# A change to a kernel

A Trainium2 kernel in raw Bass. Each change is traced through the code before it is run; then its result is given, and at the end why.

## The inputs

From the reference program:

~~~python
kernel_name = 'mk_gps_d1_gnn_r8_894e48'
~~~

The reference program's inputs, by name, type and shape:

~~~text
x: float32 [12500, 256]
src: int32 [212500]
dst: int32 [212500]
L0_gnn_W_gcn: float32 [256, 256]
L0_gnn_b_gcn: float32 [256]
L0_gnn_W_V: float32 [256, 256]
L0_mix_w_qkv: float32 [1536, 256]
L0_mix_w_out: float32 [256, 512]
L0_mix_b_out: float32 [256]
L0_ffn_sW1: float32 [256, 256]
L0_ffn_sb1: float32 [256]
L0_ffn_sW2: float32 [256, 128]
L0_ffn_sb2: float32 [128]
L0_ffn_sW3: float32 [128, 256]
L0_ffn_sb3: float32 [256]
L0_ffn_eW1: float32 [4, 256, 128]
L0_ffn_eb1: float32 [4, 128]
L0_ffn_eW2: float32 [4, 128, 64]
L0_ffn_eb2: float32 [4, 64]
L0_ffn_eW3: float32 [4, 64, 256]
L0_ffn_eb3: float32 [4, 256]
L0_ffn_gW: float32 [256, 4]
L0_ffn_gb: float32 [4]
~~~

## The kernel

This version passes the check below. Parts that the changes do not touch are left out, as marked.

~~~python
import math
from contextlib import ExitStack
import concourse.bass as bass
import numpy as np
from concourse import mybir
from concourse.bass import ds
F32, BF16, I32 = mybir.dt.float32, mybir.dt.bfloat16, mybir.dt.int32
ALU = mybir.AluOpType
ACT = mybir.ActivationFunctionType
AX = mybir.AxisListType.X
N, E = 12500, 212500
P = 128
NT = -(-N // P)
NPAD = NT * P
LAST = N - (NT - 1) * P
D = 256
K = 7
GE = K * P
NG = E // GE
TAILT = -(-(E - NG * GE) // P)
ET = NG * K + TAILT
W = 64
ZN = NPAD + W
HEADS, DH = 8, 64
INNER = HEADS * DH
NP = NT // 2
CH = 7
NCH = NT // CH
GP1 = NT
GPP = 3
NPL = (NG - GP1) // GPP
EPS_LN = 1e-5
EPS_NRM = 1e-12
BETA = 0.1
R9 = 3 * 3 * 5
LB = 8
WH = -(-W // LB) + 1
DA = -(-NPAD // (LB * P))
BG = 3
NB = NG // BG
NCA = 12
T_ACT = 3
NWEIGHTS = 18
def wait(e, sem, value):
    if isinstance(value, int) and value <= 0:
        return
    e.wait_ge(sem, value)
def build(nc, x, src_t, dst_t, dst_rows, w_kvT, w_q, w_oT, w_V, w_gcn, b_gcn, b_out, sW1, eW1, sW2, eW2,
          sW3, eW3, gW, gb, h_bias, o_bias, c_ident, c_iota, c_rank, c_limit, c_pick, c_parts, c_low, c_trash, out):
    table = nc.dram_tensor("table", (NPAD, 3 * D), BF16, kind="Internal").ap()
    zsum = nc.dram_tensor("zsum", (NPAD + P, D), F32, kind="Internal").ap()
    ctx = ExitStack()
    with ctx:
        def sb(name, shape, dt=F32):
            return ctx.enter_context(nc.sbuf_tensor(name, shape, dt))
        def sem(name):
            return ctx.enter_context(nc.semaphore(name))
        zT = sb("zT", [P, 2, ZN])
        G = sb("G", [P, 2 * K, 3 * D], BF16)
# ... lines 60 to 162 left out
        pb = [ctx.enter_context(nc.psum_tensor(f"bank{i}", [P, 512], F32)) for i in range(8)]
        AGG = [pb[s][:, 0:2 * W].rearrange("p (c w) -> p c w", c=2) for s in range(2)]
        S = {n: sem("s_" + n) for n in (
# ... lines 166 to 170 left out
            "rs stand_v stand_p stand_s xf0 xf1 xf2 xf3 xfpad tf ttr ttf ag p12 vv ssq rr y st nb u tru ut gates lg eg gap ed w5 wt wtc "
            "h1 h1e wb h2 h2e h2w pout oo st0 st1 "
            "g_idx g_gat g_e g_ch g_sum g_copy g_sc g_zero g_clear g_ztr g_zld g_zcp g_oh g_ab g_dps").split()}
        def stand(e):
            e.sem_inc(S[{"Pool": "stand_p", "SP": "stand_s"}.get(e.engine.name, "stand_v")], 1)
        def first_columns(of, engine, most):
            return nc.values_load_multi_w_load_instructions(
                of, [engine], min_val=0, max_val=most,
                skip_runtime_bounds_check_because="destinations are nodes, and the table ends past them")[1]
        def sp_group_idx(sp, g, it, s, k=K):
            wait(sp, S[f"gat{s}"], it * (16 * K))
            stand(sp)
            sp.dma_start(idx[:, s, 0:k], src_t[:, ds(g * K, k)]).then_inc(S[f"idx{s}"], 16)
# ... lines 184 to 191 left out
        def dve_onehot(dve, g, s, k=K):
            wait(dve, S["agg"], g - 1)
            nc.vector.tensor_tensor(oh[:, s, 0:k, :],
                                    dloc[:, ds(g * K, k)].unsqueeze(2).to_broadcast([P, k, W]),
                                    iota_w[:, :].unsqueeze(1).to_broadcast([P, k, W]),
                                    ALU.is_equal).then_inc(S["oh"], 1)
        def pe_group(pe, g, it, s, k=K):
            pe.wait_ge(S[f"gat{s}"], it * (16 * K) + 16 * k)
            pe.wait_ge(S["oh"], g + 1)
            wait(pe, S["acc"], g - 1)
            for j in range(k):
                for part in range(3):
                    for c in range(2):
                        o_ = part * D + c * P
                        last = nc.tensor.matmul(AGG[s][:, c, :], G[:, s * K + j, o_:o_ + P], oh[:, s, j, :],
                                                start=(j == 0 and part == 0 and c == 0),
                                                stop=(j == k - 1 and part == 2 and c == 1),
                                                skip_group_check=True)
            last.then_inc(S["agg"], 1)
        def dve_group_add(dve, g, s):
            dve.wait_ge(S["agg"], g + 1)
            wait(dve, S["acc"], g)
            b, = first_columns(base_i[0:1, ds(g, 1)], mybir.EngineType.DVE, NPAD)
            win = zT[:, :, ds(b, W)]
            nc.vector.tensor_tensor(win, win, AGG[s], ALU.add).then_inc(S["acc"], 1)
        def dve_polish(dve, v, guess, tmp, to, sem_, at_):
            V = nc.vector
# ... lines 219 to 224 left out
        KPS = (2, 7)
        def sp_kv_x(sp, i, s, last=False):
            wait(sp, S["td"], 2 * i - 2)
            stand(sp)
            if last:
                sp.wait_ge(S["xkpad"], 1)
            rows = LAST if last else P
            sp.dma_start(xk[0:rows, s, :], x[ds(i * P, rows), :]).then_inc(S[f"xk{s}"], 16)
        def act_kv_scale(act, i, it, s):
            act.wait_ge(S[f"xk{s}"], it * 16 + 16)
            wait(act, S["hth"], i - 1)
            nc.scalar.activation(tk[:, s, :], xk[:, s, :], ACT.Identity, scale=c_[:, ds(i, 1)],
                                 bias=cb[:, ds(i, 1)]).then_inc(S["td"], 1)
            nc.scalar.activation(dk[:, s, :], xk[:, s, :], ACT.Identity, scale=cD[:, ds(i, 1)],
                                 bias=cbD[:, ds(i, 1)]).then_inc(S["td"], 1)
        def pe_kv_transpose(pe, i, s):
            pe.wait_ge(S["td"], 2 * i + 2)
            wait(pe, S["tt"], i)
            for c in range(2):
                last = nc.tensor.transpose(pb[6][:, c * P:c * P + P],
                                           tk[:, s, c * P:c * P + P], ident[:, :])
            last.then_inc(S["tr"], 1)
        def act_kv_transposed(act, i, s):
            act.wait_ge(S["tr"], i + 1)
            wait(act, S["v_ps"], i - 1)
            nc.scalar.activation(ttk[:, s, :, :], pb[6][:, 0:256].rearrange(
                "p (c n) -> p c n", c=2), ACT.Copy).then_inc(S["tt"], 1)
# ... lines 252 to 272 left out
        def act_kv_norm(act, i):
            act.wait_ge(S["chain_kv"], 7 * i + 3)
            nc.scalar.activation(kn, pr, ACT.Ln).then_inc(S["kn"], 1)
            act.wait_ge(S["kn"], 2 * i + 1)
            nc.scalar.activation(kr, kn, ACT.Exp, scale=-0.5).then_inc(S["kn"], 1)
# ... lines 278 to 302 left out
        def pe_hth(pe, i, s):
            nc.tensor.matmul(pb[5][:, 0:256], tk[:, s, 0:P], dk[:, s, :], start=False, stop=False,
                             skip_group_check=True)
            nc.tensor.matmul(pb[5][:, 256:384], tk[:, s, P:D], dk[:, s, P:D], start=False, stop=False,
                             skip_group_check=True).then_inc(S["hth"], 1)
        def sp_mid(sp):
            sp.dma_start(wv_m, w_V.rearrange("(c p) n -> p c n", p=P)).then_inc(S["mid_w"], 16)
            sp.dma_start(wq_m, w_q.rearrange("(h p) n -> p h n", p=P)).then_inc(S["mid_w"], 16)
            sp.dma_start(wo_m, w_oT.rearrange("(h p) n -> p h n", p=P)).then_inc(S["mid_w"], 16)
# ... lines 312 to 368 left out
        def act_a_scale(act, j, it, s):
            wait(act, S["ttr"], 2 * j)
            for t in range(2):
                act.wait_ge(S[f"xf{2 * s + t}"], it * 16 + 16)
                nc.scalar.activation(tf[:, t, :], xf[:, 2 * s + t, :], ACT.Identity,
                                     scale=c_[:, ds(2 * j + t, 1)],
                                     bias=cb[:, ds(2 * j + t, 1)]).then_inc(S["tf"], 1)
        def pe_a_transpose(pe, j):
            for t in range(2):
                pe.wait_ge(S["tf"], 2 * j + t + 1)
                wait(pe, S["vv"], 4 * j)
                for c in range(2):
                    last = nc.tensor.transpose(pb[2][:, t * 256 + c * P:t * 256 + c * P + P],
                                               tf[:, t, c * P:c * P + P], ident[:, :])
                last.then_inc(S["ttr"], 1)
        def act_a_transposed(act, j):
            wait(act, S["p12"], 2 * j)
            for t in range(2):
                act.wait_ge(S["ttr"], 2 * j + 2)
                nc.scalar.activation(ttf[:, t, :], pb[2][:, t * 256:t * 256 + 256],
                                     ACT.Copy).then_inc(S["ttf"], 1)
# ... lines 390 to 398 left out
        def pe_a(pe, j, t):
# ... lines 400 to 408 left out
            last.then_inc(S["p12"], 1)
        def dve_a_v(dve, j):
            for t in range(2):
                n = 2 * j + t
                dve.wait_ge(S["p12"], 2 * j + 2)
                wait(dve, S["rr"], 2 * j)
                nc.vector.scalar_tensor_tensor(vv[:, t, :], bB[:, :], dsq[:, ds(n, 1)], pb[2][:, t * D:t * D + D],
                                               ALU.mult, ALU.add).then_inc(S["vv"], 1)
                dve.wait_ge(S["vv"], 2 * n + 1)
                nc.vector.scalar_tensor_tensor(vv[:, t, :], pb[3 + t][:, 0:D], deg[:, ds(n, 1)], vv[:, t, :],
                                               ALU.mult, ALU.add).then_inc(S["vv"], 1)
# ... lines 420 to 429 left out
        NCOLS = 24
        NST = 12
# ... lines 432 to 461 left out
        def dve_a_y3(dve, j):
            dve.wait_ge(S["rs"], 4 * j + 4)
            wait(dve, S["u"], 2 * j)
            dve_polish(dve, vr, rs1, nt_, rstd, S["st"], NST * j + 9)
            nc.vector.scalar_tensor_tensor(nb_, mvf[:, :, 0], -1.0, rstd, ALU.mult, ALU.mult).then_inc(S["nb"], 1)
        def act_a_norm1(act, j):
            act.wait_ge(S["st"], NST * j + 1)
            nc.scalar.activation(rs0, lo, ACT.Ln, scale=2.0 ** 20).then_inc(S["rs"], 1)
            act.wait_ge(S["rs"], 4 * j + 1)
            nc.scalar.activation(rs0, rs0, ACT.Exp, scale=-0.5, bias=lnb[:, :]).then_inc(S["rs"], 1)
        def act_a_norm2(act, j):
            act.wait_ge(S["st"], NST * j + 9)
            nc.scalar.activation(rs1, vr, ACT.Ln).then_inc(S["rs"], 1)
            act.wait_ge(S["rs"], 4 * j + 3)
            nc.scalar.activation(rs1, rs1, ACT.Exp, scale=-0.5).then_inc(S["rs"], 1)
        def act_a_u(act, j, s):
            wait(act, S["tru"], j)
            act.wait_ge(S["nb"], j + 1)
            for t in range(2):
                nc.scalar.activation(uu[:, t, :], yy[:, s, t, :], ACT.Identity, scale=rstd[:, t:t + 1],
                                     bias=nb_[:, t:t + 1]).then_inc(S["u"], 1)
        def pe_b_transpose(pe, j):
            pe.wait_ge(S["u"], 2 * j + 2)
            wait(pe, S["h2w"], 2 * j)
            for t in range(2):
                for c in range(2):
                    last = nc.tensor.transpose(pb[5][:, c * 256 + t * P:c * 256 + t * P + P],
                                               uu[:, t, c * P:c * P + P], ident[:, :])
            last.then_inc(S["tru"], 1)
        def act_b_transposed(act, j):
            act.wait_ge(S["tru"], j + 1)
            wait(act, S["h1"], 6 * j)
            nc.scalar.activation(uT, pb[5][:, :].rearrange("p (c n) -> p c n", c=2),
                                 ACT.Copy).then_inc(S["ut"], 1)
        H1PS = [pb[b][:, h * 256:h * 256 + 256] for b in (6, 7, 6) for h in range(2)]
        H2PS = [pb[7][:, 0:256], pb[7][:, 256:512], pb[6][:, 0:256]]
        WBPS = [pb[5][:, 0:256], pb[5][:, 256:512]]
        OPS = [pb[7][:, 0:256], pb[7][:, 256:512]]
        GPS = pb[5][:, 0:8].rearrange("p (t e) -> p t e", t=2)
        WTPS = pb[5][0:R9, 0:256]
        def pe_b_gates(pe, j):
            pe.wait_ge(S["ut"], j + 1)
            for t in range(2):
                for c in range(2):
                    last = nc.tensor.matmul(GPS[:, t, :], uT[:, c, t * P:t * P + P], gw[:, c, :],
                                            start=(c == 0), stop=(c == 1))
            last.then_inc(S["gates"], 1)
        def pe_b_first(pe, j, ms):
            for m in ms:
                if m == 0:
                    wait(pe, S["oo"], 2 * j)
                if m == 4:
                    pe.wait_ge(S["h1e"], 6 * j + 2)
                for c in range(2):
                    last = nc.tensor.matmul(H1PS[m], w1[:, c, m, :], uT[:, c, :],
                                            start=(c == 0), stop=(c == 1))
                last.then_inc(S["h1"], 1)
        def act_b_first(act, j, ms):
            for m in ms:
                act.wait_ge(S["h1"], 6 * j + m // 2 * 2 + 2)
                if m == 0:
                    wait(act, S["h2"], 3 * j)
                nc.scalar.activation(h1[:, m, :], H1PS[m], ACT.Relu, bias=hb[:, m:m + 1]).then_inc(S["h1e"], 1)
        NGATE = 21
        def dve_b_gate1(dve, j):
            ga = S["gap"]
            dve.wait_ge(S["gates"], j + 1)
            nc.vector.tensor_tensor(lg, GPS, gbB[:, :].rearrange("p (t e) -> p t e", t=2),
                                    ALU.add).then_inc(ga, 1)
            dve.wait_ge(ga, NGATE * j + 1)
            nc.vector.tensor_reduce(v2[0], lg, AX, ALU.max).then_inc(ga, 1)
            dve.wait_ge(ga, NGATE * j + 2)
            nc.vector.tensor_tensor(lg, lg, v2[0].unsqueeze(2).to_broadcast([P, 2, 4]),
                                    ALU.subtract).then_inc(ga, 1)
        def act_b_gate1(act, j):
            act.wait_ge(S["gap"], NGATE * j + 3)
            nc.scalar.activation(e_g, lg, ACT.Exp).then_inc(S["eg"], 1)
        def dve_b_gate2(dve, j):
            ga = S["gap"]
            n = [3]
            def chain(ins):
                ins.then_inc(ga, 1)
                n[0] += 1
                dve.wait_ge(ga, NGATE * j + n[0])
            V = nc.vector
            rk = rank[:, :].rearrange("p (t e) -> p t e", t=2)
            def bc(v):
                return v.unsqueeze(2).to_broadcast([P, 2, 4])
            dve.wait_ge(S["eg"], j + 1)
            chain(V.tensor_reduce(v2[1], e_g, AX, ALU.add))
            chain(V.reciprocal(v2[2], v2[1]))
            chain(V.tensor_tensor(gt, e_g, bc(v2[2]), ALU.mult))
            chain(V.tensor_reduce(v2[3], gt, AX, ALU.max))
            chain(V.tensor_tensor(t8, gt, bc(v2[3]), ALU.is_equal))
            chain(V.tensor_tensor(t8, t8, rk, ALU.mult))
            chain(V.tensor_reduce(v2[4], t8, AX, ALU.max))
            chain(V.tensor_tensor(o1, rk, bc(v2[4]), ALU.is_equal))
            chain(V.scalar_tensor_tensor(g2, o1, -4.0, gt, ALU.mult, ALU.add))
            chain(V.tensor_reduce(v2[5], g2, AX, ALU.max))
            V.tensor_tensor(v2[7], v2[5], v2[3], ALU.subtract).then_inc(S["lg"], 1)
            chain(V.tensor_tensor(t8, g2, bc(v2[5]), ALU.is_equal))
            chain(V.tensor_tensor(t8, t8, rk, ALU.mult))
            chain(V.tensor_reduce(v2[6], t8, AX, ALU.max))
            chain(V.tensor_tensor(o2, rk, bc(v2[6]), ALU.is_equal))
            assert n[0] == NGATE - 4
        def act_b_gate2(act, j):
            act.wait_ge(S["lg"], j + 1)
            nc.scalar.activation(v2[8], v2[7], ACT.Exp).then_inc(S["ed"], 1)
        def dve_b_gate3(dve, j):
            ga = S["gap"]
            V = nc.vector
            def bc(v):
                return v.unsqueeze(2).to_broadcast([P, 2, 4])
            dve.wait_ge(S["ed"], j + 1)
            V.tensor_scalar(v2[11], v2[8], 1.0, None, ALU.add).then_inc(ga, 1)
            dve.wait_ge(ga, NGATE * j + NGATE - 3)
            V.reciprocal(v2[9], v2[11]).then_inc(ga, 1)
            dve.wait_ge(ga, NGATE * j + NGATE - 2)
            V.tensor_tensor(o1, o1, bc(v2[9]), ALU.mult).then_inc(ga, 1)
            V.tensor_tensor(v2[10], v2[8], v2[9], ALU.mult).then_inc(ga, 1)
            dve.wait_ge(ga, NGATE * j + NGATE)
            V.tensor_tensor(o2, o2, bc(v2[10]), ALU.mult).then_inc(S["w5"], 1)
            dve.wait_ge(S["w5"], 6 * j + 1)
            V.tensor_tensor(w5[:, :, 0:4], o1, o2, ALU.add).then_inc(S["w5"], 1)
            dve.wait_ge(S["w5"], 6 * j + 2)
            wait(dve, S["wt"], j)
            def thrice(v):
                return v.unsqueeze(2).to_broadcast([P, 2, 3, 5])
            V.tensor_copy(w9[:, :, 0], thrice(w5)).then_inc(S["w5"], 1)
            dve.wait_ge(S["w5"], 6 * j + 3)
            V.tensor_tensor(w5r, w5, w9[:, :, 0, 0], ALU.subtract).then_inc(S["w5"], 1)
            dve.wait_ge(S["w5"], 6 * j + 4)
            V.tensor_copy(w9[:, :, 1], thrice(w5r)).then_inc(S["w5"], 1)
            dve.wait_ge(S["w5"], 6 * j + 5)
            V.tensor_tensor(w9[:, :, 2], thrice(w5r), w9[:, :, 1], ALU.subtract).then_inc(S["w5"], 1)
        def pe_b_weights(pe, j):
            pe.wait_ge(S["w5"], 6 * j + 6)
            for t in range(2):
                last = nc.tensor.matmul(WTPS[:, t * P:t * P + P], w9[:, t].rearrange("p i j e -> p (i j e)"),
                                        ident_b[:, :], start=True, stop=True)
            last.then_inc(S["wt"], 1)
        def dve_b_weights(dve, j):
            dve.wait_ge(S["wt"], j + 1)
            wait(dve, S["pout"], 2 * j)
            nc.vector.tensor_copy(wT[0:R9, :], WTPS).then_inc(S["wtc"], 1)
        def pe_b_second(pe, j):
            pe.wait_ge(S["wtc"], j + 1)
            pe.wait_ge(S["h1e"], 6 * j + 6)
            for r in range(2):
                last = nc.tensor.matmul(WBPS[r], pick_b[:, r, :], wT[0:R9, :], start=True, stop=True)
            last.then_inc(S["wb"], 1)
            for c in range(2):
                last = nc.tensor.matmul(H2PS[0], w2s[:, c, :], h1[:, c, :], start=(c == 0), stop=(c == 1))
            last.then_inc(S["h2"], 1)
            for r in range(2):
                for e in range(2):
                    last = nc.tensor.matmul(H2PS[1 + r][e * 64:e * 64 + 64, :], w2e[:, 2 * r + e, :],
                                            h1[:, 2 + 2 * r + e, :], start=True, stop=True)
                last.then_inc(S["h2"], 1)
        def act_b_second(act, j):
            wait(act, S["pout"], 2 * j)
            for m in range(3):
                act.wait_ge(S["h2"], 3 * j + max(m, 1) + 1)
                nc.scalar.activation(h2[:, m, :], H2PS[m], ACT.Relu, bias=hb[:, 6 + m:7 + m]).then_inc(S["h2e"], 1)
        def dve_b_second(dve, j):
            dve.wait_ge(S["wb"], j + 1)
            for r in range(2):
                dve.wait_ge(S["h2e"], 3 * j + 2 + r)
                nc.vector.tensor_tensor(h2[:, 1 + r, :], h2[:, 1 + r, :], WBPS[r], ALU.mult).then_inc(S["h2w"], 1)
        def pe_b_out(pe, j):
            pe.wait_ge(S["h2e"], 3 * j + 3)
            pe.wait_ge(S["h2w"], 2 * j + 2)
            for t in range(2):
                o_ = t * P
                nc.tensor.matmul(OPS[t], h2[:, 0, o_:o_ + P], w3[:, 0, :], start=True, stop=False)
                nc.tensor.matmul(OPS[t], wT[0:R9, o_:o_ + P], ob9[:, :], start=False, stop=False)
                for r in range(2):
                    last = nc.tensor.matmul(OPS[t], h2[:, 1 + r, o_:o_ + P], w3[:, 1 + r, :],
                                            start=False, stop=(r == 1))
                last.then_inc(S["pout"], 1)
        def dve_b_out(dve, j, it, s):
            wait(dve, S[f"st{s}"], it * 32)
            for t in range(2):
                dve.wait_ge(S["pout"], 2 * j + 2)
                nc.vector.tensor_tensor(oo[:, s, t, :], yy[:, s, t, :], OPS[t], ALU.add).then_inc(S["oo"], 1)
        def sp_b_out(sp, j, s, last=False):
            for t in range(2):
                sp.wait_ge(S["oo"], 2 * j + t + 1)
                stand(sp)
                rows = LAST if last and t == 1 else P
                sp.dma_start(out[ds((2 * j + t) * P, rows), :], oo[0:rows, s, t, :]).then_inc(S[f"st{s}"], 16)
        g_row_i = arena[:, 5400:5528].bitcast(I32)
        g_row, g_cmp = arena[:, 5528:5656], arena[:, 5656:5784]
        g_eq = arena[:, 5784:5848].bitcast(BF16)
        g_sum, g_z = arena[:, 5848:6104], arena[:, 6104:6360]
        g_dst, g_cnt, g_tgt = arena[:, 6360:6361], arena[:, 6361:6362], arena[:, 6362:6363]
        g_tgt_i = arena[:, 6363:6364].bitcast(I32)
        trash, low = arena[:, 6364:6365], arena[:, 6400:6528]
        free = zflat[:, 18000:18000 + 4 * ET]
        g_hi_i, g_lo_i = free[:, 0:ET].bitcast(I32), free[:, ET:2 * ET].bitcast(I32)
        g_hi, g_lo = free[:, 2 * ET:3 * ET], free[:, 3 * ET:4 * ET]
        GD = 11
        g_oha = G[:, 0:4, :].rearrange("p k f -> p (k f)")[:, 0:GD * P].rearrange("p (k n) -> p k n", k=GD)
        g_ohb = G[:, 4:8, :].rearrange("p k f -> p (k f)")[:, 0:GD * P].rearrange("p (k n) -> p k n", k=GD)
        deg_dram = nc.dram_tensor("deg_dram", (1, DA * P * LB), F32, kind="Internal").ap()
        def tiles_in_pairs(engine, step):
            step(0, 0, 0)
            step(1, 0, 1)
            with engine.Fori(1, NP - 1) as it:
                step(it * 2, it, 0)
                step(it * 2 + 1, it, 1)
            step(NT - 2, NP - 1, 0)
            step(NT - 1, NP - 1, 1)
        def pairs_with_groups(engine, step):
            step(0, 0, 0)
            step(1, 0, 1)
            with engine.Fori(1, NPL // 2 - 1) as it:
                step(it * 2, it, 0)
                step(it * 2 + 1, it, 1)
            step(NPL - 2, NPL // 2 - 1, 0)
            step(NPL - 1, NPL // 2 - 1, 1)
        def pairs_alone(engine, step):
            step(0, 0, 0)
            step(1, 0, 1)
            with engine.Fori(1, NP // 2 - 1) as it:
                step(it * 2, it, 0)
                step(it * 2 + 1, it, 1)
            for j in range(NP - 3, NP):
                step(j, j // 2, j % 2)
        def group_at(j, it, s, n):
            return j * GPP + (GP1 + n), it * GPP + (GP1 + GPP * s + n) // 2, (GPP * s + n) % 2
        def choose(engine, fast, general):
            engine.wait_ge(S["flag"], 1)
            f = engine.value_load(flag_i[0:1, 0:1], min_val=0, max_val=1)
            with engine.If(f == 0):
                fast()
            with engine.Else():
                general()
        NSPLIT = 6
        def constant(i, value):
            return isinstance(i, int) and i == value
        block = ctx.enter_context(nc.Block())
        a_var, a_gd, a_gs, a_gn, a_di, a_sd, a_rn, a_m, a_t = (
            arena[:, 8700 + 100 * k:8700 + 100 * k + NT] for k in range(9))
        @block.sync
        def _(sp):
            sp.dma_start(dst_i, dst_t).then_inc(S["dst"], 16)
            for to, of in ((lim, c_limit), (ident[:, :], c_ident), (iota[:, :], c_iota.to_broadcast([P, P])),
                           (rank[:, :], c_rank.to_broadcast([P, 8]))):
                sp.dma_start(to, of).then_inc(S["const"], 16)
            def load_chunk(c, it, s):
                wait(sp, S[f"xuse{s}"], it)
                stand(sp)
                sp.dma_start(xc[:, s, :, :], x[ds(c * (CH * P), CH * P), :].rearrange(
                    "(k p) d -> p k d", p=P)).then_inc(S[f"xin{s}"], 16)
            def reload_chunk(c, s):
                if constant(c, 0) or constant(c, 1):
                    sp.wait_ge(S[f"xuse{s}"], NCH // 2)
                else:
                    sp.wait_ge(S["t_ra"], c * T_ACT - T_ACT)
                    sp.wait_ge(S["t_rp"], c * (CH - T_ACT) - (CH - T_ACT))
                stand(sp)
                if constant(c, NCH - 1):
                    load_last()
                else:
                    sp.dma_start(xc[:, s, :, :], x[ds(c * (CH * P), CH * P), :].rearrange(
                        "(k p) d -> p k d", p=P)).then_inc(S[f"xin{s}"], 16)
            def load_last():
                c = NCH - 1
                sp.dma_start(xc[:, 1, 0:CH - 1, :], x[c * CH * P:c * CH * P + (CH - 1) * P, :].rearrange(
                    "(k p) d -> p k d", p=P)).then_inc(S["xin1"], 16)
                sp.dma_start(xc[0:LAST, 1, CH - 1, :], x[(NT - 1) * P:N, :]).then_inc(S["xin_last"], 16)
            load_chunk(0, 0, 0)
            load_chunk(1, 0, 1)
            with sp.Fori(1, NCH // 2 - 1) as it:
                load_chunk(it * 2, it, 0)
                load_chunk(it * 2 + 1, it, 1)
            load_chunk(NCH - 2, NCH // 2 - 1, 0)
            sp.wait_ge(S["xpad"], 1)
            load_last()
            loads = ((wkv[:, :, :], w_kvT.rearrange("(c p) n -> p c n", p=P)),
                     (wg[:, :, :], w_gcn.rearrange("(c p) n -> p c n", p=P)),
                     (bB[:, :], b_gcn.to_broadcast([P, D])), (boB[:, :], b_out.to_broadcast([P, D])),
                     (gbB[:, 0:4], gb.to_broadcast([P, 4])), (gbB[:, 4:8], gb.to_broadcast([P, 4])),
                     (hb[:, :], h_bias), (ob[:, :], o_bias), (pick[:, :, :], c_pick), (parts[:, :], c_parts),
# ... lines 747 to 756 left out
            def degrees():
                sp.wait_ge(S["deg_q"], 1)
                sp.dma_start(deg_dram.rearrange("o (a p l) -> (o p) a l", p=P, l=LB),
                             deg_q.rearrange("p (a l) -> p a l", l=LB)).then_inc(S["deg_row"], 16)
                sp.wait_ge(S["deg_row"], 16)
                sp.dma_start(deg_98, deg_dram[:, 0:NPAD].rearrange("o (n p) -> (o n) p", p=P)).then_inc(
                    S["deg_98"], 16)
            choose(sp, degrees, lambda: sp.nop())
            def store_chunk(c, s):
                sp.wait_ge(S["t_lo"], c + 1)
                stand(sp)
                sp.dma_start(table[ds(c * (CH * P), CH * P), :].rearrange("(k p) f -> p k f", p=P),
                             tb[:, s, :, :]).then_inc(S[f"t_out{s}"], 16)
# ... lines 770 to 781 left out
            def load_kv(i, s):
                if not constant(i, NT - 2) and not constant(i, NT - 1):
                    sp_kv_x(sp, i + 2, s, constant(i, NT - 3))
            def pairs_end(j):
                if j + 2 < NP:
                    sp_a(sp, j + 2, j % 2, j + 2 == NP - 1)
                sp_b_out(sp, j - 1, (j - 1) % 2)
# ... lines 789 to 792 left out
                def step(i, it, s):
                    load_kv(i, s)
                    sp_group_idx(sp, i + 2, it + 1, s)
# ... lines 796 to 806 left out
                def pair(j, it, s):
                    sp_a(sp, j + 2, s)
                    for n in range(GPP):
                        g, turn, slot = group_at(j, it, s, n)
                        sp_group_idx(sp, g + 2, turn + 1, slot)
                        if n == 0 and not constant(j, 0):
                            sp_b_out(sp, j - 1, 1 - s)
# ... lines 814 to 836 left out
                def tile(i):
                    wait(sp, S["g_sc"], i * 16)
                    stand(sp)
                    sp.dma_start(idx[:, 0, 0:1], src_t[:, ds(i, 1)], allow_slow_non_contiguous=True).then_inc(S["g_idx"], 16)
                    sp.dma_start(idx[:, 0, 1:2], dst_t[:, ds(i, 1)], allow_slow_non_contiguous=True).then_inc(S["g_idx"], 16)
                    sp.dma_start(g_row_i, dst_rows[ds(i, 1), :].to_broadcast([P, P])).then_inc(S["g_idx"], 16)
# ... lines 843 to 846 left out
                def back(n):
                    wait(sp, S["g_ztr"], n)
                    stand(sp)
                    sp.dma_start(g_z, zsum[ds(n * P, P), :]).then_inc(S["g_zld"], 16)
# ... lines 851 to 947 left out
        def _(act):
            def sums(c, it, s):
                n = [0]
                def step(ins):
                    ins.then_inc(S["ast"], 1)
                    n[0] += 1
                def settle():
                    act.wait_ge(S["ast"], c * (2 * CH + 3) + n[0])
# ... lines 956 to 978 left out
            def t_first(c, it, s):
                act.wait_ge(S["t_ra"], c * T_ACT + T_ACT)
                act.wait_ge(S["t_rp"], c * (CH - T_ACT) + (CH - T_ACT))
                wait(act, S[f"t_out{s}"], it * 16)
                nc.scalar.activation(tb[:, s, :, 0:D], tc[:, s, :, :], ACT.Copy).then_inc(S["t_hi"], 1)
            def t_second(c, s):
                act.wait_ge(S["t_r1"], c + 1)
                nc.scalar.activation(tb[:, s, :, D:2 * D], rc, ACT.Copy).then_inc(S["t_mid"], 1)
# ... lines 987 to 992 left out
            def guess(v, to, scale=1.0, bias=0.0):
                nc.scalar.activation(to, v, ACT.Ln, scale=scale).then_inc(S["colg"], 1)
                n[0] += 1
                act.wait_ge(S["colg"], n[0])
                nc.scalar.activation(to, to, ACT.Exp, scale=-0.5, bias=bias).then_inc(S["colg"], 1)
                n[0] += 1
# ... lines 999 to 1022 left out
            def kv(i, it, s):
                if not constant(i, NT - 1):
                    act_kv_transposed(act, i + 1, 1 - s)
                act_kv(act, i, s)
                if not (constant(i, NT - 1) or constant(i, NT - 2)):
                    act_kv_scale(act, i + 2, it + 1, s)
                act_kv_norm(act, i)
# ... lines 1030 to 1038 left out
            def pair(j, it, s):
                more = not constant(j, NP - 1)
                act_b_transposed(act, j)
                act_b_gate1(act, j)
                if more and not constant(j, NP - 2):
                    act_a_scale(act, j + 2, it + 1, s)
                act_b_gate2(act, j)
                act_b_first(act, j, (0, 1, 2, 3))
                if more:
                    act_a_relu(act, j + 1)
                act_b_first(act, j, (4, 5))
                if more:
                    act_a_norm1(act, j + 1)
                act_b_second(act, j)
                if more:
                    if not constant(j, NP - 2):
                        act_a_transposed(act, j + 2)
# ... lines 1056 to 1065 left out
            def fast():
                keys()
                pairs_with_groups(act, pair)
                for j in range(NPL, NP):
                    pair(j, j // 2, j % 2)
            def general():
                keys()
                pairs_alone(act, pair)
            choose(act, fast, general)
        @block.vector
        def _(dve):
            V = nc.vector
            def chain(signal):
                n = [0]
                def run(ins):
                    ins.then_inc(S[signal], 1)
                    n[0] += 1
                    dve.wait_ge(S[signal], n[0])
                return run
# ... lines 1085 to 1135 left out
                def counted(b, s, n=BG):
                    dve.wait_ge(S["deg_ps"], b + 1)
                    for k in range(BG):
                        wait(dve, S[f"deg_add{k}"], b - 1)
                    V.tensor_copy(counts[:, s, 0:n * WH], pb[s][0:LB, 0:n * WH]).then_inc(S["deg_cp"], 1)
# ... lines 1141 to 1167 left out
                def onehots(i):
                    wait(dve, S["g_dps"], i)
                    for of, to, n in ((g_hi, g_oha, NT), (g_lo, g_ohb, P)):
                        V.tensor_tensor(to[:, :, 0:n], of[:, ds(i * GD, GD)].unsqueeze(2).to_broadcast([P, GD, n]),
                                        iota[:, 0:n].unsqueeze(1).to_broadcast([P, GD, n]),
                                        ALU.is_equal).then_inc(S["g_oh"], 1)
                onehots(0)
                with dve.Fori(1, ET // GD) as i:
                    onehots(i)
            choose(dve, degrees_onehots, degrees_general)
            def stats(c):
                s, n = c % 2, (c - NCA + 1) * CH
                dve.wait_ge(S[f"xin{s}"], c // 2 * 16 + 16)
                for k in range(CH):
                    V.bn_stats(bns[:, k, :], xc[:, s, k, :]).then_inc(S["bn"], 1)
                dve.wait_ge(S["bn"], n)
                stand(dve)
                for k in range(CH):
                    V.bn_aggr(bna[:, k, :], bns[:, k, :]).then_inc(S["bna"], 1)
                dve.wait_ge(S["bna"], n)
                V.tensor_copy(stat[:, c * CH:(c + 1) * CH, :], bna[:, :, :]).then_inc(S[f"xuse{s}"], 1)
                dve.wait_ge(S[f"xuse{s}"], c // 2 + 1)
            dve.wait_ge(S["xuse1"], NCH // 2 - 1)
            V.memset(xc[:, 1, CH - 1, :], 0.0).then_inc(S["xpad"], 1)
            for c in range(NCA, NCH):
                if c == NCH - 1:
                    dve.wait_ge(S["xin_last"], 16)
                stats(c)
            dve.wait_ge(S["ast"], NCA * (2 * CH + 3))
            dve.wait_ge(S["weights"], 16 * NWEIGHTS)
            wh = wkv[:, :, :].rearrange("p c (h d) -> p (c h) d", d=DH)
            step = chain("wcent")
            step(V.tensor_reduce(wmean, wh, AX, ALU.add))
            step(V.tensor_scalar(wmean, wmean, 1.0 / DH, None, ALU.mult))
            step(V.tensor_tensor(wh, wh, wmean.unsqueeze(2).to_broadcast([P, 32, DH]), ALU.subtract))
            mean, var = stat[:, :, 0], stat[:, :, 1]
            n = [0]
            def step(ins):
                ins.then_inc(S["cols"], 1)
                n[0] += 1
                dve.wait_ge(S["cols"], n[0])
            def polish(v, guess, to):
                dve_polish(dve, v, guess, a_t, to, S["cols"], n[0])
                n[0] += 3
            step(V.tensor_scalar(a_var, var, EPS_LN, None, ALU.add))
            dve.wait_ge(S["colg"], 2)
            polish(a_var, a_gs, a_sd)
            step(V.tensor_tensor(a_t, var, a_sd, ALU.mult))
            step(V.scalar_tensor_tensor(a_t, a_t, float(D), a_sd, ALU.mult, ALU.mult))
            step(V.tensor_scalar(a_m, a_t, EPS_NRM ** 2, None, ALU.max))
            dve.wait_ge(S["colg"], 4)
            polish(a_m, a_gn, a_rn)
            step(V.tensor_tensor(a_m, a_m, a_rn, ALU.mult))
            choose(dve, degrees_collect, lambda: dve.nop())
            dve.wait_ge(S["deg_t"], 2)
            V.tensor_scalar(deg[:, :], pb[6][:, 0:NT], 1.0, None, ALU.add).then_inc(S["deg_c"], 1)
            dve.wait_ge(S["deg_c"], 1)
            dve.wait_ge(S["colg"], 6)
            polish(deg[:, :], a_gd, a_di)
            step(V.tensor_tensor(dsq[:, :], deg[:, :], a_di, ALU.mult))
            step(V.tensor_tensor(q[:, :], a_m, dsq[:, :], ALU.mult))
            step(V.tensor_tensor(q2[:, :], q[:, :], q[:, :], ALU.mult))
            step(V.tensor_scalar(q264[:, :], q2[:, :], 1.0 / DH, None, ALU.mult))
            step(V.tensor_scalar(tiny2[:, :], deg[:, :], EPS_NRM ** 2, None, ALU.mult))
            step(V.tensor_tensor(a_t, a_sd, a_rn, ALU.mult))
            step(V.tensor_tensor(c_[:, :], a_t, a_di, ALU.mult))
            step(V.scalar_tensor_tensor(cb[:, :], mean, -1.0, c_[:, :], ALU.mult, ALU.mult))
            step(V.tensor_tensor(cD[:, :], c_[:, :], deg[:, :], ALU.mult))
            step(V.tensor_tensor(cbD[:, :], cb[:, :], deg[:, :], ALU.mult))
            assert n[0] == NCOLS, n[0]
            def rest(c, s):
                dve.wait_ge(S["t_hi"], c + 1)
                wait(dve, S["t_lo"], c)
                V.tensor_tensor(rc, tc[:, s, :, :], tb[:, s, :, 0:D], ALU.subtract).then_inc(S["t_r1"], 1)
            def third(c, s):
                dve.wait_ge(S["t_mid"], c + 1)
                V.tensor_tensor(tb[:, s, :, 2 * D:3 * D], rc, tb[:, s, :, D:2 * D],
                                ALU.subtract).then_inc(S["t_lo"], 1)
            rest(0, 0)
            third(0, 0)
            rest(1, 1)
            third(1, 1)
            with dve.Fori(1, NCH // 2) as it:
                for s in range(2):
                    rest(it * 2 + s, s)
                    third(it * 2 + s, s)
            dve.wait_ge(S["t_lo"], NCH)
            def clear():
                V.memset(bd, 0.0).then_inc(S["zero_l"], 1)
                step = chain("split")
                part = ks[0:R9, 0, 0:P].bitcast(BF16)
                step(V.tensor_copy(ident_b[:, :], ident[:, :]))
                step(V.tensor_copy(pick_b[:, :, :], pick[:, :, :]))
                for i in range(3):
                    step(V.tensor_copy(part, ob[:, :]))
                    if i == 0:
                        step(V.tensor_scalar(ob9[:, :], part, parts[:, 0:1], None, ALU.mult))
                    else:
                        step(V.scalar_tensor_tensor(ob9[:, :], part, parts[:, i:i + 1], ob9[:, :], ALU.mult, ALU.add))
                    if i < 2:
                        step(V.tensor_tensor(ob[:, :], ob[:, :], part, ALU.subtract))
                dve.wait_ge(S["zclear"], NCH)
            def pad_kv(i):
                if constant(i, NT - 3):
                    dve.wait_ge(S["td"], 2 * (NT - 2))
                    V.memset(xk[:, 1, :], 0.0).then_inc(S["xkpad"], 1)
            def pad_a(j):
                if constant(j, NP - 3):
                    dve.wait_ge(S["y"], 6 * (NP - 2))
                    V.memset(xf[:, 1, :], 0.0).then_inc(S["xfpad"], 1)
            def pairs_begin(groups):
                dve_a_sum(dve, 0, groups)
                dve_a_v(dve, 0)
                dve_a_y1(dve, 0, 0)
                dve_a_y2(dve, 0, 0)
                dve_a_stats(dve, 0, 0)
                dve_a_y3(dve, 0)
                dve_a_sum(dve, 1, groups)
            def tiles(kv):
                kv(0, 0, 0)
                kv(1, 0, 1)
                with dve.Fori(1, NP - 2) as it:
                    kv(it * 2, it, 0)
                    kv(it * 2 + 1, it, 1)
                for i in range(NT - 4, NT):
                    kv(i, i // 2, i % 2)
            def pair(j, it, s, grouped):
                more = not constant(j, NP - 1)
                g0 = group_at(j, it, s, 0)[0]
                slot = s
                pad_a(j)
                dve_b_gate1(dve, j)
                dve_b_gate2(dve, j)
                dve_b_gate3(dve, j)
                if grouped:
                    dve_group_add(dve, g0, slot)
                    dve_onehot(dve, g0 + 2, slot)
                dve_b_weights(dve, j)
                if more:
                    dve_a_v(dve, j + 1)
                if grouped:
                    dve_group_add(dve, g0 + 1, 1 - slot)
                    dve_onehot(dve, g0 + 3, 1 - slot)
                if more:
                    dve_a_y1(dve, j + 1, 1 - s)
                    dve_a_y2(dve, j + 1, 1 - s)
                dve_b_second(dve, j)
                if more:
                    dve_a_stats(dve, j + 1, 1 - s)
                    dve_a_y3(dve, j + 1)
                if grouped:
                    dve_group_add(dve, g0 + 2, slot)
                    dve_onehot(dve, g0 + 4, slot, TAILT if constant(j, NPL - 1) else K)
                if more and not constant(j, NP - 2):
                    dve_a_sum(dve, j + 2, g0 + 3 if grouped else None)
                dve_b_out(dve, j, it, s)
            def fast():
                clear()
                dve_onehot(dve, 0, 0)
                def kv(i, it, s):
                    dve_onehot(dve, i + 1, 1 - s)
                    pad_kv(i)
                    dve_kv(dve, i, s)
                    dve_group_add(dve, i, s)
                tiles(kv)
                dve_mid(dve)
                dve_onehot(dve, GP1 + 1, (GP1 + 1) % 2)
                pairs_begin(GP1)
                pairs_with_groups(dve, lambda j, it, s: pair(j, it, s, True))
                dve_group_add(dve, NG - 1, 0)
                dve_group_add(dve, NG, 1)
                dve.wait_ge(S["acc"], NG + 1)
                for j in range(NPL, NP):
                    pair(j, j // 2, j % 2, False)
            def general():
                V.memset(tc[:, 0, :, :], 0.0).then_inc(S["g_zero"], 1)
                dve.wait_ge(S["zclear"], NCH)
                dve.wait_ge(S["g_clear"], 16 * (NCH + 3))
                def tile(i):
                    ch = [0]
                    def step(ins):
                        ins.then_inc(S["g_ch"], 1)
                        ch[0] += 1
                        dve.wait_ge(S["g_ch"], i * 7 + ch[0])
                    dve.wait_ge(S["g_idx"], i * 48 + 48)
                    step(V.tensor_copy(g_row, g_row_i))
                    step(V.tensor_copy(g_dst, idx[:, 0, 1:2]))
                    V.tensor_scalar(g_eq, g_row, g_dst, None, ALU.is_equal).then_inc(S["g_e"], 1)
                    step(V.scalar_tensor_tensor(g_cmp, g_row, g_dst, low, ALU.is_equal, ALU.mult))
                    step(V.tensor_reduce(g_cnt, g_cmp, AX, ALU.max))
                    step(V.tensor_tensor(g_tgt, trash, g_dst, ALU.subtract))
                    step(V.scalar_tensor_tensor(g_tgt, g_tgt, g_cnt, g_dst, ALU.mult, ALU.add))
                    step(V.tensor_copy(g_tgt_i, g_tgt))
                    dve.wait_ge(S["g_sum"], i + 1)
                    V.tensor_copy(g_sum, pb[0][:, 0:D]).then_inc(S["g_copy"], 1)
                tile(0)
                with dve.Fori(1, ET) as i:
                    tile(i)
                def back(n):
                    dve.wait_ge(S["g_ztr"], n + 1)
                    V.tensor_copy(zT[:, :, ds(n * P, P)],
                                  pb[1][:, 0:D].rearrange("p (c n) -> p c n", c=2)).then_inc(S["g_zcp"], 1)
                back(0)
                with dve.Fori(1, NT) as n:
                    back(n)
                dve.wait_ge(S["g_zcp"], NT)
                clear()
                def kv(i, it, s):
                    pad_kv(i)
                    dve_kv(dve, i, s)
                tiles(kv)
                dve_mid(dve)
                pairs_begin(None)
                pairs_alone(dve, lambda j, it, s: pair(j, it, s, False))
            choose(dve, fast, general)
        @block.tensor
        def _(pe):
            T = nc.tensor
            pe.wait_ge(S["consts_made"], 3)
            pe.wait_ge(S["base_f"], 2)
            T.matmul(pb[7][:, 0:NG + 1], ones[0:1, :], base_f, start=True, stop=True).then_inc(S["base_b"], 1)
            pe.wait_ge(S["base_f"], 5)
            T.matmul(pb[6][:, 0:NG + 1], ones[0:1, :], high_f, start=True, stop=True).then_inc(S["base_b"], 1)
            pe.wait_ge(S["const"], 64)
            pe.wait_ge(S["range_v"], 1)
            T.transpose(pb[7][0:1, 256:256 + P], mx[:, 2:3], ident[:, :]).then_inc(S["range_t"], 1)
            def degrees_fast():
                def count(b, s, groups=BG, k=K):
                    pe.wait_ge(S["deg_oh"], b * 2 + (NSPLIT + 2))
                    wait(pe, S["deg_cp"], b - 1)
                    for g in range(groups):
                        for j in range(k):
                            last = T.matmul(pb[s][0:LB, g * WH:(g + 1) * WH], oh_lo[:, s, g * K + j, :],
                                            oh_hi[:, s, g * K + j, :], start=(j == 0), stop=(j == k - 1))
                    last.then_inc(S["deg_ps"], 1)
                count(0, 0)
                count(1, 1)
                with pe.Fori(1, NB // 2) as it:
                    count(it * 2, 0)
                    count(it * 2 + 1, 1)
                count(NB - 1, 0)
                count(NB, 1, 1, TAILT)
                pe.wait_ge(S["deg_sum"], BG - 1)
                for a in range(DA):
                    last = T.transpose(pb[6][:, a * LB:(a + 1) * LB], deg_8[:, 0, a * P:(a + 1) * P],
                                       ident[0:LB, 0:LB])
                last.then_inc(S["deg_t"], 1)
                pe.wait_ge(S["deg_98"], 16)
                T.transpose(pb[6][:, 0:NT], deg_98, ident[0:NT, 0:NT]).then_inc(S["deg_t"], 1)
            def degrees_general():
                def count(i):
                    pe.wait_ge(S["g_oh"], i * 2 + 2)
                    for k in range(GD):
                        last = T.matmul(pb[6][:, 0:NT], g_ohb[:, k, :], g_oha[:, k, 0:NT], start=first and k == 0,
                                        stop=False, skip_group_check=True)
                    last.then_inc(S["g_dps"], 1)
                first = True
                count(0)
                first = False
                with pe.Fori(1, ET // GD) as i:
                    count(i)
                pe.wait_ge(S["g_dps"], ET // GD)
                T.nop().then_inc(S["deg_t"], 2)
            choose(pe, degrees_fast, degrees_general)
            def start_sums():
                pe.wait_ge(S["zero_l"], 1)
                pe.wait_ge(S["wcent"], 3)
                for bank in (4, 5):
                    T.matmul(pb[bank][:, :], bd[:, 0, :], wkv[:, 0, 0:INNER], start=True, stop=False,
                             skip_group_check=True).then_inc(S["psum0"], 1)
                pe_kv_transpose(pe, 0, 0)
            def tiles(grouped):
                def kv(i, it, s):
                    if not constant(i, NT - 1):
                        pe_kv_transpose(pe, i + 1, 1 - s)
                    pe_kv(pe, i, s)
                    if not constant(i, 0):
                        pe_dots(pe, i - 1, 1 - s)
                    pe_hth(pe, i, s)
                    if grouped:
                        pe_group(pe, i, it, s)
                tiles_in_pairs(pe, kv)
                pe_dots(pe, NT - 1, 1)
            def pair(j, it, s, grouped):
                more = not constant(j, NP - 1)
                at_ = [group_at(j, it, s, n) for n in range(GPP)]
                if more:
                    pe_a(pe, j + 1, 0)
                pe_b_gates(pe, j)
                if grouped:
                    pe_group(pe, *at_[0])
                if more:
                    pe_a(pe, j + 1, 1)
                pe_b_first(pe, j, (0, 1))
                if grouped:
                    pe_group(pe, *at_[1])
                pe_b_first(pe, j, (2, 3, 4, 5))
                pe_b_weights(pe, j)
                pe_b_second(pe, j)
                if more and not constant(j, NP - 2):
                    pe_a_transpose(pe, j + 2)
                if grouped:
                    pe_group(pe, *at_[2])
                pe_b_out(pe, j)
                if more:
                    pe_b_transpose(pe, j + 1)
            def fast():
                start_sums()
                tiles(True)
                pe_mid(pe)
                pe_a_transpose(pe, 0)
                for t in range(2):
                    pe_a(pe, 0, t)
                pe_a_transpose(pe, 1)
                pe_b_transpose(pe, 0)
                pairs_with_groups(pe, lambda j, it, s: pair(j, it, s, True))
                pe_group(pe, NG - 1, NG // 2, 0)
                pe_group(pe, NG, NG // 2, 1, TAILT)
                for j in range(NPL, NP):
                    pair(j, j // 2, j % 2, False)
            def general():
                def tile(i):
                    pe.wait_ge(S["g_gat"], i * 16 + 16)
                    pe.wait_ge(S["g_e"], i + 1)
                    wait(pe, S["g_copy"], i)
                    for part in range(3):
                        last = T.matmul(pb[0][:, 0:D], g_eq, G[:, 0, part * D:part * D + D],
                                        start=(part == 0), stop=(part == 2))
                    last.then_inc(S["g_sum"], 1)
                tile(0)
                with pe.Fori(1, ET) as i:
                    tile(i)
                def back(n):
                    pe.wait_ge(S["g_zld"], n * 16 + 16)
                    wait(pe, S["g_zcp"], n)
                    for c in range(2):
                        last = T.transpose(pb[1][:, c * P:c * P + P], g_z[:, c * P:c * P + P], ident[:, :])
                    last.then_inc(S["g_ztr"], 1)
                back(0)
                with pe.Fori(1, NT) as n:
                    back(n)
                start_sums()
                tiles(False)
                pe_mid(pe)
                pe_a_transpose(pe, 0)
                for t in range(2):
                    pe_a(pe, 0, t)
                pe_a_transpose(pe, 1)
                pe_b_transpose(pe, 0)
                pairs_alone(pe, lambda j, it, s: pair(j, it, s, False))
            choose(pe, fast, general)
def kernel(x, src, dst, L0_gnn_W_gcn, L0_gnn_b_gcn, L0_gnn_W_V, L0_mix_w_qkv, L0_mix_w_out, L0_mix_b_out,
           L0_ffn_sW1, L0_ffn_sb1, L0_ffn_sW2, L0_ffn_sb2, L0_ffn_sW3, L0_ffn_sb3, L0_ffn_eW1, L0_ffn_eb1,
           L0_ffn_eW2, L0_ffn_eb2, L0_ffn_eW3, L0_ffn_eb3, L0_ffn_gW, L0_ffn_gb):
    import concourse.bacc as _bacc
    from concourse.bass_utils import run_bass_kernel_spmd as _run
    def edge_tiles(a, fill):
        a = np.asarray(a)
        whole = a[:NG * GE].reshape(NG, P, K).transpose(1, 0, 2).reshape(P, NG * K)
        tail = np.full(TAILT * P, fill, a.dtype)
        tail[:E - NG * GE] = a[NG * GE:]
        return np.concatenate([whole, tail.reshape(TAILT, P).T], axis=1)
    dst_t = edge_tiles(dst, N)
    limit = np.zeros((1, NG + 1), np.float32)
    for j in range(NPL):
        for n in range(GPP):
            limit[0, GP1 + GPP * j + n] = 2 * P * (j + 2)
    limit[0, GP1 + GPP * NPL:] = 2 * P * (NPL + 2)
    pick = np.zeros((3, 3, 5, 2, P), np.float32)
    which = np.zeros((3, 3, 5, 3), np.float32)
    for i in range(3):
        which[:, i, :, i] = 1.0
    for e in range(4):
        pick[:, 0, e, e // 2, (e % 2) * 64:(e % 2) * 64 + 64] = 1.0
    w_qkv = np.asarray(L0_mix_w_qkv)
    arrays = {
        "x": x, "src_t": edge_tiles(src, 0), "dst_t": dst_t, "dst_rows": dst_t.T,
        "w_kvT": w_qkv[INNER:].T, "w_q": w_qkv[:INNER], "w_oT": np.asarray(L0_mix_w_out).T,
        "w_V": L0_gnn_W_V, "w_gcn": L0_gnn_W_gcn, "b_gcn": np.asarray(L0_gnn_b_gcn)[None],
        "b_out": np.asarray(L0_mix_b_out)[None], "sW1": L0_ffn_sW1, "eW1": L0_ffn_eW1, "sW2": L0_ffn_sW2,
        "eW2": L0_ffn_eW2, "sW3": L0_ffn_sW3, "eW3": np.asarray(L0_ffn_eW3).reshape(4 * 64, D),
        "gW": L0_ffn_gW, "gb": np.asarray(L0_ffn_gb)[None],
        "h_bias": np.concatenate([np.asarray(a).reshape(-1, P) for a in (
            L0_ffn_sb1, L0_ffn_eb1, L0_ffn_sb2, L0_ffn_eb2)], axis=0).T,
        "o_bias": np.tile(np.concatenate([np.asarray(L0_ffn_eb3), np.asarray(L0_ffn_sb3)[None]], axis=0), (9, 1)),
        "c_ident": np.eye(P, dtype=np.float32), "c_iota": np.arange(P, dtype=np.float32)[None],
        "c_rank": np.array([[4, 3, 2, 1, 4, 3, 2, 1]], np.float32), "c_limit": limit, "c_pick": pick.reshape(R9, 2, P),
        "c_parts": which.reshape(R9, 3),
        "c_low": np.tril(np.ones((P, P), np.float32), -1),
        "c_trash": (NPAD + np.arange(P, dtype=np.float32))[:, None],
    }
    nc = _bacc.Bacc("TRN2", target_bir_lowering=False, num_devices=1)
    feed, args = {}, []
    for name, a in arrays.items():
        a = np.ascontiguousarray(a)
        feed[f"in_{name}"] = a
        args.append(nc.dram_tensor(f"in_{name}", a.shape, mybir.dt.from_np(a.dtype), kind="ExternalInput").ap())
    args.append(nc.dram_tensor("out_rows", (N, D), F32, kind="ExternalOutput").ap())
    build(nc, *args)
    return _run(nc, [feed], core_ids=[0]).results[0]["out_rows"]
~~~

## The check

Each version is built for the chip and then run in the instruction-level simulator with its race detector on. The run must end, and the outputs must be finite and agree with the reference within bounds. A version can fail by a data race, a semaphore race, a deadlock, NaN or inf, wrong values, a read of memory that it has not written, or a refusal by the build. The simulator fills memory that was never written with NaN and refuses most reads of bytes that still belong to an earlier tile.

## Change 1, to the kernel above

~~~diff
--- before.py
+++ after.py
@@ -606,13 +606,14 @@
             nc.vector.tensor_copy(wT[0:R9, :], WTPS).then_inc(S["wtc"], 1)
         def pe_b_second(pe, j):
             pe.wait_ge(S["wtc"], j + 1)
-            pe.wait_ge(S["h1e"], 6 * j + 6)
+            pe.wait_ge(S["h1e"], 6 * j + 2)
             for r in range(2):
                 last = nc.tensor.matmul(WBPS[r], pick_b[:, r, :], wT[0:R9, :], start=True, stop=True)
             last.then_inc(S["wb"], 1)
             for c in range(2):
                 last = nc.tensor.matmul(H2PS[0], w2s[:, c, :], h1[:, c, :], start=(c == 0), stop=(c == 1))
             last.then_inc(S["h2"], 1)
+            pe.wait_ge(S["h1e"], 6 * j + 6)
             for r in range(2):
                 for e in range(2):
                     last = nc.tensor.matmul(H2PS[1 + r][e * 64:e * 64 + 64, :], w2e[:, 2 * r + e, :],
@@ -1299,12 +1300,12 @@
                 dve_b_gate1(dve, j)
                 dve_b_gate2(dve, j)
                 dve_b_gate3(dve, j)
+                if more:
+                    dve_a_v(dve, j + 1)
                 if grouped:
                     dve_group_add(dve, g0, slot)
                     dve_onehot(dve, g0 + 2, slot)
                 dve_b_weights(dve, j)
-                if more:
-                    dve_a_v(dve, j + 1)
                 if grouped:
                     dve_group_add(dve, g0 + 1, 1 - slot)
                     dve_onehot(dve, g0 + 3, 1 - slot)
@@ -1461,8 +1462,8 @@
                 pe_b_first(pe, j, (0, 1))
                 if grouped:
                     pe_group(pe, *at_[1])
+                pe_b_weights(pe, j)
                 pe_b_first(pe, j, (2, 3, 4, 5))
-                pe_b_weights(pe, j)
                 pe_b_second(pe, j)
                 if more and not constant(j, NP - 2):
                     pe_a_transpose(pe, j + 2)
~~~

### Trace

1. The diff, hunk by hunk.
- 1a, `pe_b_second`: the opening wait on `h1e` drops from `6*j+6` to `6*j+2`. It now guards the writes to `WBPS` (bank 5) and `H2PS[0]` (`pb[7][:, 0:256]`).
- 1b, `pe_b_second`: a wait `h1e >= 6*j+6` is added before the writes to `H2PS[1]` (bank 7) and `H2PS[2]` (bank 6).
- 2, vector `pair`: `dve_a_v(j+1)` moves ahead of `dve_group_add(g0)`, `dve_onehot(g0+2)` and `dve_b_weights(j)`. It touches `p12`, `rr`, `vv` and banks 2, 3, 4.
- 3, tensor `pair`: `pe_b_weights(j)` moves ahead of `pe_b_first(j, (2,3,4,5))`. It touches `w5`, `wt` and `WTPS` (bank 5).

2. Bank map. `H1PS` is built from `for b in (6, 7, 6) for h in range(2)`, so m=0,1 sit in bank 6, m=2,3 in bank 7 (columns 0:256 and 256:512), and m=4,5 in bank 6. `H2PS[0]` is `pb[7][:, 0:256]`, the same bytes as `H1PS[2]`.

3. Meaning of `h1e`. `act_b_first` increments it once per m, in order. At j=0 the value 2 means m=0,1 are evacuated, 4 means m=2,3 as well, 6 means all. At j=24 those values are 146, 148, 150, and at j=48 they are 290, 292, 294.

4. Hunk 1a, SBUF inputs. The `H2PS[0]` matmuls read `h1[:, 0, :]` and `h1[:, 1, :]`, written by the activations for m=0,1, and `h1e >= 6j+2` covers both. The `WBPS` matmuls read `wT` and overwrite `WTPS`, and `pe.wait_ge(S["wtc"], j + 1)` covers both.

5. Hunk 1a, PSUM output. Are the scalar reads of `H1PS[2]` and `H1PS[3]` finished before `H2PS[0]` is written? That needs `h1e >= 6j+4`. The tensor engine's waits before this write are:
- `h1e >= 6j+2`, at m=4 and again at the head of `pe_b_second`;
- `w5 >= 6j+6`;
- `wtc >= j+1`.

Can a vector signal carry the order? `w5` follows `ed >= j+1` from `act_b_gate2(j)`, which precedes `act_b_first(j, (0,1,2,3))` in the scalar program, so it says nothing about m=2,3. `wtc` follows `wt`, `pout >= 2j` (previous pair), `dve_group_add(g0)` (tensor signals) and now `dve_a_v(j+1)`.

6. Does the moved `dve_a_v(j+1)` carry it? It waits `p12 >= 2j+4` from `pe_a(j+1, 1)`, which is issued before `pe_b_first(j, (0,1))`, and `rr >= 2j+2`. `act_a_relu`, `pe_a` and `dve_a_y1` are left out. The call `act_a_relu(act, j + 1)` in pair j cannot be what meets that `rr` count. In the passing code the `vv` writes of `dve_a_v(j+1)` come after that wait, and the count `2(j+1)` with two signals a pair covers pairs 0..j, one pair earlier. No printed line ties `wtc` to activation m=2 or m=3 of pair j.

7. Trip j=0. The tensor engine writes bank 7 for m=2,3 (`h1` reaches 4), passes `h1e >= 2`, writes m=4,5, passes `wtc >= 1` and `h1e >= 2`, writes `WBPS`, then writes `pb[7][:, 0:256]` with `start=True`. The scalar engine meanwhile runs `activation(h1[:, 2, :], H1PS[2], ...)` after `h1 >= 4`. A read and a write of the same bytes have no semaphore between them. Since `wtc` is now produced before m=2..5 are issued, little time separates them either. The Trainium skill, page "PSUM — Partial Sum Buffer", states that a TensorE write and a ScalarE read on one bank and quadrant collide, even at different columns, so the m=3 read is exposed too. At j=24 the wait is 146 where 148 is needed, at j=48 it is 290 against 292. The lines are shared by `fast` and `general`. This is a race on every trip.

8. Hunk 1b. The later matmuls read `h1[:, 2..5, :]` and write `pb[7][:, 256:512]` and `pb[6][:, 0:256]`. `h1e >= 6j+6` covers them all. `act_b_second` at m=0 waits `h2 >= 3j+2`, which comes after that wait.

9. Hunks 2 and 3, a cycle? `pe_b_weights(j)` needs `w5 >= 6j+6` from `dve_b_gate3(j)`, which needs `ed` and `gates`. Both arrive without m=2..5. The scalar engine blocks at m=2 on `h1 >= 6j+4` only after `act_b_gate2`. `pe_group(at_[1])` needs `oh >= g0+2` and `acc >= g0`, both from the previous vector pair. `dve_a_v(j+1)` needs `pe_a(j+1, 1)`, behind `pe_group(g0)`, whose `oh` and `acc` counts are also from the previous pair. The printed lines form no cycle.

10. Hunk 3, bank 5. `WTPS` overwrites `GPS`. The vector read of `GPS` in `dve_b_gate1` is chained through `gap` ahead of `w5 = 6j+6`. The copy into `uT` out of bank 5 is covered by `ut >= j+1` in `pe_b_gates`. Bank 5 stays ordered.

11. Weighing. No operand, shape or allocation is new, so the build should accept the kernel, and no printed wait deadlocks. The write of `H2PS[0]` into bank 7 against the scalar reads of `H1PS[2]` and `H1PS[3]` is unordered from pair 0 on. The race detector should report it before any value comparison. The forecast is a data race in PSUM bank 7.

Verdict before the run: it fails with a data race (chance of passing: 6 in 100).

### Result

The version failed with a data race.

~~~text
PsumBankConflict: PSUM bank conflict (core 0): Activation READ(bank7) and the earlier PE WRITE(bank7) both use PSUM bank 7, partitions 0-31, and nothing orders them: the earlier instruction is PE instruction #7123 and engine Activation is only synchronized with PE instructions through #7115.
Prior Instruction I-8072 :  PE Matmult out=[dt.float32@bank7_set:[[512, 128], [1, 256]]] in=[dt.float32@arena_set+6144:[[9856, 128], [1, 256]], dt.float32@w2s_set+128:[[256, 128], [1, 128]]] start_tensor_calc=False stop_tensor_calc=True tile_size=(128, 128) tile_position=(0, 0)  update:S[s_h2]++1
Current Instruction I-2010 : ACT Activation wait:S[s_h1]>=4 out=[dt.float32@arena_set+6400:[[9856, 128], [1, 256]]] in=[dt.float32@bank7_set:[[512, 128], [1, 256]], dt.float32@hb_set+2:[[9, 128], [1, 1]], 1, 0] func=ActivationFunctionType.Relu  update:S[s_h1e]++1
~~~

## Trying a fix

Steps 5 and 7 found this. The current Activation, waiting `s_h1` >= 4 with `hb` at +2, is m=2 at j=0; prior PE #7123, updating `s_h2`, closes `H2PS[0]`; #7115 is Activation's synchronized limit. The opening `h1e` wait must count m=3: `6 * j + 4`.

~~~diff
--- before.py
+++ after.py
@@ -607,5 +607,5 @@
         def pe_b_second(pe, j):
             pe.wait_ge(S["wtc"], j + 1)
-            pe.wait_ge(S["h1e"], 6 * j + 2)
+            pe.wait_ge(S["h1e"], 6 * j + 4)
             for r in range(2):
                 last = nc.tensor.matmul(WBPS[r], pick_b[:, r, :], wT[0:R9, :], start=True, stop=True)
~~~

Count `6 * j + 4` places both scalar reads of bank 7, m=2 and m=3, before `H2PS[0]`. They need only `h1 >= 6 * j + 4`, issued earlier on the tensor engine, so no cycle appears. Bank 6 keeps the later `6 * j + 6` wait. The remaining risk is a second fault from the moved `dve_a_v` or `pe_b_weights`, resting on left-out lines such as `act_a_relu`; that risk looks small. Chance of passing: 90 in 100.

The patched version passed the check.

The run confirms that 4 is enough at the opening wait, with both reorderings kept; no hunk was tested alone, and the patched version was not run on a chip. The fault is cured with slightly more order than needed: `WBPS` needs no `h1e` count, so its overlap with m=2,3 is given up. "Must" is too strong, since a wait just before `H2PS[0]` would also do. "Need only" holds for the waits printed at m=2 and m=3 themselves; ahead of them in the scalar program stand others, such as `wait(act, S["h2"], 3 * j)` at m=0, which counts the previous pairs.

## Why change 1 failed

The rule is in the Trainium skill, page "PSUM — Partial Sum Buffer": accesses by two engines to one bank and quadrant need a semaphore between them. Before the change, the opening `6 * j + 6` in `pe_b_second` protected these lines, since it counted every first-layer Relu of the pair.

A chip would be exposed too (not run): a late Relu can read second-layer sums instead of first-layer ones, and that page states that overlapping accesses raise a collision error and return wrong data.

The trace in hindsight. The trace's forecast was right, and steps 5 and 7 decided it. One clause of step 7 is false as written: only the `wt` matmuls are issued before m=2..5, and no wait orders the vector copy that raises `wtc` ahead of them. Step 5's list omits the tensor engine's earlier waits, such as `ut`, `oo`, `oh` and `acc`; no printed line makes them cover the m=2 read. Step 6 rested on left-out lines and a guess: "two signals a pair" for `rr`, whose increments are not printed; the message settles it, since no chain through `wtc` ordered the m=2 read. Step 9 covered printed waits only; the patched version keeps both reorderings and its run ended, so they form no cycle in the simulator. The m=3 exposure of step 7 is not named in the message; the patched version's count of 4 covers it.

To carry over. When a wait is lowered to the count that the next matmul's inputs need, check its PSUM output as well: find every earlier read or write of that bank and quadrant on another engine, and confirm that this count or another wait orders each of them before the matmul.
